# A change to a kernel

A Trainium2 kernel in Tile for eight cores. Each change is traced through the code before it is run; then its result is given, and at the end why.

## The reference

~~~python
import numpy as np
import jax
import jax.numpy as jnp
def _softmax(x, axis=-1):
    return jax.nn.softmax(x, axis=axis)
def _gelu(x):
    return jax.nn.gelu(x, approximate=True)
def _silu(x):
    return jax.nn.silu(x)
def _sigmoid(x):
    return jax.nn.sigmoid(x)
def _layernorm(x, axis=-1, eps=1e-05):
    m = jnp.mean(x, axis=axis, keepdims=True)
    v = jnp.var(x, axis=axis, keepdims=True)
    return (x - m) / jnp.sqrt(v + eps)
def _scatter_add(tgt, idx, src, axis=0):
    return tgt.at[idx].add(src)
def _segment_sum(src, seg, n):
    return jax.ops.segment_sum(src, seg, n)
kernel_name = 'mk_adj_preln_d2_adj_r2_4a18cd'
def setup_float32(seed: int=0):
    np.random.seed(seed)
    _w = jnp.asarray
    def _rec_inputs():
        import jax
        import jax.numpy as jnp
        _gk = jax.random.key(0)
        x = -0.0005207 + 1.001 * jax.random.normal(jax.random.fold_in(_gk, 1), (2048, 256), jnp.float32)
        _w = (1.0 + jnp.arange(2048, dtype=jnp.float32)) ** (-0.5)
        _w = _w / _w.mean()
        _pij = jnp.clip(0.0078125 * _w[:, None] * _w[None, :], 0.0, 1.0)
        _a = jax.random.uniform(jax.random.fold_in(_gk, 2), (2048, 2048)) < _pij
        _af = _a.astype(jnp.float32)
        adj = _af
        return (x, adj)
    x, adj = _rec_inputs()
    def _L0_gnn_setup():
        import jax, jax.numpy as jnp
        import numpy as np
        N = 2048
        INPUT_DIM = 256
        KEY_DIM = 64
        OUT_DIM = 256
        N_HEADS = 8
        IDENTITY_BIAS = 0.01
        MASK_VAL = 1e+16
        def _xavier(key, shape, gain=np.sqrt(2.0)):
            std = gain * np.sqrt(2.0 / (shape[-2] + shape[-1]))
            return jax.random.normal(key, shape, dtype=jnp.float32) * np.float32(std)
        key = jax.random.key(0)
        kx, ka, kk, kq, kv, ko = jax.random.split(key, 6)
        node_matrix = jax.random.normal(kx, (N, INPUT_DIM), dtype=jnp.float32)
        adjacency_matrix = jax.random.bernoulli(ka, 0.01, (N, N)).astype(jnp.float32)
        Wks = _xavier(kk, (N_HEADS, INPUT_DIM, KEY_DIM))
        Wqs = _xavier(kq, (N_HEADS, INPUT_DIM, KEY_DIM))
        Wvs = _xavier(kv, (N_HEADS, INPUT_DIM, KEY_DIM))
        Wo = _xavier(ko, (N_HEADS, KEY_DIM, OUT_DIM))
        return {'node_matrix': node_matrix, 'adjacency_matrix': adjacency_matrix, 'Wks': Wks, 'Wqs': Wqs, 'Wvs': Wvs, 'Wo': Wo}
    _L0_gnn_all = _L0_gnn_setup()
    _L0_gnn_in = {k: v for k, v in _L0_gnn_all.items() if k in ('Wks', 'Wqs', 'Wvs', 'Wo')}
    del _L0_gnn_all
    def _L1_gnn_setup():
        import jax, jax.numpy as jnp
        import numpy as np
        EPS = 1e-08
        key = jax.random.key(0)
        k1, k2, k3, k4 = jax.random.split(key, 4)
        N, IN, OUT = (4096, 256, 256)
        x = jax.random.normal(k1, (N, IN), dtype=jnp.float32)
        adj = jax.random.uniform(k2, (N, N), dtype=jnp.float32)
        W = jax.random.normal(k3, (OUT, IN), dtype=jnp.float32) * (1.0 / np.sqrt(IN))
        b = jax.random.normal(k4, (OUT,), dtype=jnp.float32) * 0.01
        return {'x': x, 'adj': adj, 'W': W, 'b': b}
    _L1_gnn_all = _L1_gnn_setup()
    _L1_gnn_in = {k: v for k, v in _L1_gnn_all.items() if k in ('W', 'b')}
    del _L1_gnn_all
    return {'x': x, 'adj': adj, 'L0_gnn_Wks': _L0_gnn_in['Wks'], 'L0_gnn_Wqs': _L0_gnn_in['Wqs'], 'L0_gnn_Wvs': _L0_gnn_in['Wvs'], 'L0_gnn_Wo': _L0_gnn_in['Wo'], 'L1_gnn_W': _L1_gnn_in['W'], 'L1_gnn_b': _L1_gnn_in['b']}
def reference_float32(x, adj, L0_gnn_Wks, L0_gnn_Wqs, L0_gnn_Wvs, L0_gnn_Wo, L1_gnn_W, L1_gnn_b):
    import jax
    import jax.numpy as jnp
    def _L0_gnn_ref(node_matrix, adjacency_matrix, Wks, Wqs, Wvs, Wo):
        import jax, jax.numpy as jnp
        import numpy as np
        N = 2048
        INPUT_DIM = 256
        KEY_DIM = 64
        OUT_DIM = 256
        N_HEADS = 8
        IDENTITY_BIAS = 0.01
        MASK_VAL = 1e+16
        def _xavier(key, shape, gain=np.sqrt(2.0)):
            std = gain * np.sqrt(2.0 / (shape[-2] + shape[-1]))
            return jax.random.normal(key, shape, dtype=jnp.float32) * np.float32(std)
        n = node_matrix.shape[0]
        kd = Wks.shape[-1]
        eye = jnp.eye(n, dtype=node_matrix.dtype)
        adj = jnp.maximum(adjacency_matrix, eye)
        q = jnp.einsum('nd,hdk->hnk', node_matrix, Wqs)
        k = jnp.einsum('nd,hdk->hnk', node_matrix, Wks)
        v = jnp.einsum('nd,hdk->hnk', node_matrix, Wvs)
        scores = jnp.einsum('hqk,hmk->hqm', q, k) * kd ** (-0.5)
        scores = scores + IDENTITY_BIAS * eye - MASK_VAL * (1.0 - adj)
        att = jax.nn.softmax(scores, axis=-1)
        return jnp.einsum('hqm,hmk,hko->qo', att, v, Wo)
    def _L1_gnn_ref(x, adj, W, b):
        import jax, jax.numpy as jnp
        import numpy as np
        EPS = 1e-08
        deg = adj.sum(axis=1)
        dis = (deg + EPS) ** (-0.5)
        a_norm = dis[:, None] * adj * dis[None, :]
        h = a_norm @ x
        return h @ W.T + b
    h = jnp.maximum(_layernorm(x, axis=-1), 0.0)
    x = x + _L0_gnn_ref(h, adj, L0_gnn_Wks, L0_gnn_Wqs, L0_gnn_Wvs, L0_gnn_Wo)
    h = jnp.maximum(_layernorm(x, axis=-1), 0.0)
    x = x + _L1_gnn_ref(h, adj, L1_gnn_W, L1_gnn_b)
    return x
_drawn_inputs = setup_float32
def setup_float32(seed=0):
    import zlib
    import numpy as np
    out = dict(_drawn_inputs(seed))
    spreads = {}
    factors = {'L1_gnn_b': 8.0}
    for name, (base, spread) in spreads.items():
        noise = np.random.default_rng([zlib.crc32(name.encode()), seed]).standard_normal(out[name].shape)
        drawn = base * np.exp(spread * noise) if base else spread * noise
        out[name] = jnp.asarray(drawn.astype(out[name].dtype))
    for name, factor in factors.items():
        out[name] = (out[name] * factor).astype(out[name].dtype)
    return out
def setup_inputs():
    return {k: jnp.asarray(v).astype(jnp.bfloat16) for k, v in setup_float32(0).items()}
def reference(**inputs):
    out = reference_float32(**{k: v.astype(jnp.float32) for k, v in inputs.items()})
    return jax.tree.map(lambda v: v.astype(jnp.bfloat16), out)
~~~

## The kernel

This version passes the check below.

~~~python
import math
import concourse.bass as bass
from concourse import mybir
BF = mybir.dt.bfloat16
F32 = mybir.dt.float32
ACT = mybir.ActivationFunctionType
ALU = mybir.AluOpType
GROUPS = [list(range(8))]
N, D, H, KD = 2048, 256, 8, 64
ROWS = 256
NP = 4
VW = KD + 1
POOL_MASKS = (6, 9, 12, 15, 18, 21, 24)
VC = 2 * 2 * VW
def input_shard_spec():
    rows = ("core_a", "core_b", "hbm")
    return {"x": (rows, None), "adj": (rows, None)}
def kernel(tc, ins, outs):
    nc = tc.nc
    out = outs[0]
    x_d, adj_d = ins["x"], ins["adj"]
    wk_d, wq_d, wv_d, wo_d = (ins["L0_gnn_" + k] for k in ("Wks", "Wqs", "Wvs", "Wo"))
    w_d, b_d = ins["L1_gnn_W"], ins["L1_gnn_b"]
    pid = nc.vector.partition_id()
    nc.scalar.preload_act_table_set("natural_log_exp_and_others")
    with (
        tc.sbuf_pool(name="const", bufs=1) as cp,
        tc.sbuf_pool(name="work", bufs=3) as wp,
        tc.psum_pool(name="psum", bufs=1) as pp,
    ):
        kr = [cp.tile([128, 8, ROWS], BF, name=f"kr{i}") for i in range(NP)]
        vr = [cp.tile([128, 8, VC], BF, name=f"vr{i}") for i in range(NP)]
        hr = [cp.tile([128, 8, D + 2], BF, name=f"hr{i}") for i in range(2)]
        recs = cp.tile([128, 2, NP, 2], F32, name="recs")
        ones = cp.tile([128, 1], BF, name="ones")
        half = cp.tile([128, 1], F32, name="half")
        orr = [cp.tile([128, 8, D], BF, name=f"orr{i}") for i in range(2)]
        shared = [*kr, *vr, *hr, *orr]
        x_sb = cp.tile([128, 2, D], BF, name="x_sb")
        wl = {nm: cp.tile([128, H, 2 * KD], BF, name="w" + nm) for nm in "kqv"}
        lnd = cp.tile([128, 4], F32, name="lnd")
        wl2 = {nm: cp.tile([128, 2, 2 * KD], BF, name="w2" + nm) for nm in "kq"}
        wr = {nm: [cp.tile([128, 2, n], BF, name=f"r{nm}{n}") for n in (128, 384)] for nm in "kq"}
        adj_sb = [cp.tile([128, N], BF, name=f"adj{t}") for t in range(2)]
        wo_sb = cp.tile([128, NP, D], BF, name="wo_sb")
        w_sb = cp.tile([128, 2, D], BF, name="w_sb")
        b_sb = cp.tile([128, D], BF, name="b_sb")
        ident = cp.tile([128, 128], BF, name="ident")
        eyeb = cp.tile([128, 128], BF, name="eyeb")
        eps = cp.tile([128, 2], F32, name="eps")
        ks = [cp.tile([128, ROWS], BF, name=f"ks{i}") for i in range(NP)]
        vs = cp.tile([128, NP, 2, 2, VW], BF, name="vs")
        qz = [cp.tile([128, 2, 2, 128], BF, name=f"qz{c}") for c in range(NP)]
        hn = cp.tile([128, 2, D], BF, name="hn")
        hT = [cp.tile([128, 2, 128], BF, name=f"hT{t}") for t in range(2)]
        AT = [cp.tile([128, 16, 128], BF, name=f"AT{t}") for t in range(2)]
        raw = cp.tile([128, 2, 128], BF, name="raw")
        delta = cp.tile([128, 2, 128], BF, name="delta")
        minus = cp.tile([128, 1], BF, name="minus")
        deg = cp.tile([128, 2], F32, name="deg")
        dis = cp.tile([128, 2], F32, name="dis")
        wT = cp.tile([128, 2, D], BF, name="wT")
        xb = cp.tile([128, 2, D], F32, name="xb")
        gT = cp.tile([128, 2, 2, 128], BF, name="gT")
        def load_w(nm, src, eng, h0, h1):
            dst = wl2[nm] if h1 == 2 else wl[nm]
            eng.dma_start(out=dst[:, 0:h1 - h0, :], in_=src[h0:h1, :, :].rearrange("h (p i) k -> p h (i k)", i=2))
        def reorder_w(nm, part, eng):
            src, n = ((wl2[nm], 2), (wl[nm], 6))[part]
            eng.tensor_copy(out=wr[nm][part][:].rearrange("p i (h k) -> p h i k", h=n),
                            in_=src[:, 0:n, :].rearrange("p h (i k) -> p h i k", i=2))
        def load_adj(t):
            nc.sync.dma_start(out=adj_sb[t][:], in_=adj_d[t * 128:(t + 1) * 128, :])
        def hold(t):
            nc.gpsimd.memset(t, 0.0)
        def layernorm_stats(src, name):
            st = wp.tile([128, 6], F32, name="st" + name)
            nc.vector.bn_stats(st[:], src)
            mv = wp.tile([128, 2], F32, name="mv" + name)
            nc.vector.bn_aggr(mv[:], st[:])
            return mv
        def rsqrt(dst, src, eps_ap):
            ln = wp.tile(list(src.shape), F32, name="ln")
            nc.scalar.activation(ln[:], src, ACT.Ln, bias=eps_ap)
            nc.scalar.activation(dst, ln[:], ACT.Exp, scale=-0.5)
        def slow_rows(t, gather):
            bias = wp.tile([128, N], F32, name="slow_bias", bufs=1)
            adjm = wp.tile([128, N], BF, name="slow_adj", bufs=1)
            nc.vector.tensor_copy(out=adjm[:], in_=adj_sb[t][:])
            own = bass.ds(pid * ROWS + t * 128, 128)
            nc.vector.tensor_tensor(out=adjm[:, own], in0=adjm[:, own], in1=ident[:], op=ALU.max)
            nc.vector.tensor_scalar(out=bias[:], in0=adjm[:], scalar1=-1.0, scalar2=1e16, op0=ALU.add, op1=ALU.mult)
            eye = wp.tile([128, 128], F32, name="slow_eye", bufs=1)
            nc.vector.tensor_scalar_mul(out=eye[:], in0=ident[:], scalar1=0.01)
            nc.vector.tensor_tensor(out=bias[:, own], in0=bias[:, own], in1=eye[:], op=ALU.add)
            x1 = pp.tile([128, D], F32, name="slow_x1", tag="tr")
            nc.tensor.matmul(x1[:], ident[:], x_sb[:, t, :], start=True, stop=False)
            for c in range(NP):
                att = wp.tile([128, 2, KD], BF, name="slow_att")
                for hh in range(2):
                    S = wp.tile([128, N], F32, name="slow_s", bufs=1)
                    for j in range(4):
                        ps = pp.tile([128, 512], F32, name="slow_sc", tag="sc", bufs=3)
                        nc.tensor.matmul(ps[:], qz[c][:, t, hh, :], kr[c][:, 2 * j:2 * j + 2, :].rearrange("p r q -> p (r q)"), start=True, stop=True)
                        cols = slice(512 * j, 512 * j + 512)
                        nc.vector.scalar_tensor_tensor(out=S[:, cols], in0=ps[:], scalar=KD ** -0.5, in1=bias[:, cols],
                                                       op0=ALU.mult, op1=ALU.add)
                    top = wp.tile([128, 1], F32, name="slow_top")
                    nc.vector.tensor_reduce(out=top[:], in_=S[:], axis=mybir.AxisListType.X, op=ALU.max)
                    neg = wp.tile([128, 1], F32, name="slow_neg")
                    nc.vector.tensor_scalar_mul(out=neg[:], in0=top[:], scalar1=-1.0)
                    p = wp.tile([128, N], BF, name="slow_p", bufs=1)
                    nc.scalar.activation(p[:], S[:], ACT.Exp, bias=neg[:])
                    pT = wp.tile([128, 16, 128], BF, name="slow_pt", bufs=1)
                    for g in range(2):
                        tp = pp.tile([128, 8, 128], BF, name="slow_tp", tag="sc", bufs=3)
                        for k in range(8):
                            nc.tensor.transpose(tp[:, k, :], p[:, (8 * g + k) * 128:(8 * g + k + 1) * 128], ident[:])
                        nc.vector.tensor_copy(out=pT[:, 8 * g:8 * g + 8, :], in_=tp[:])
                    a = pp.tile([128, VW], F32, name="slow_av", tag="av")
                    for kt in range(16):
                        o = ((kt % 2) * 2 + hh) * VW
                        nc.tensor.matmul(a[:], pT[:, kt, :], vr[c][:, kt // 2, o:o + VW], start=kt == 0, stop=kt == 15)
                    rec = wp.tile([128, 1], F32, name="slow_rec")
                    nc.vector.reciprocal(rec[:], a[:, KD:VW])
                    nc.vector.tensor_scalar_mul(out=att[:, hh, :], in0=a[:, 0:KD], scalar1=rec[:])
                tp = pp.tile([128, 128], BF, name="slow_atp", tag="sc", bufs=3)
                nc.tensor.transpose(tp[:], att[:].rearrange("p h k -> p (h k)"), ident[:])
                attT = wp.tile([128, 128], BF, name="slow_attT")
                nc.vector.tensor_copy(out=attT[:], in_=tp[:])
                nc.tensor.matmul(x1[:], attT[:], wo_sb[:, c, :], start=False, stop=c == 3)
            mv = layernorm_stats(x1[:], "s")
            ln = wp.tile([128, 1], F32, name="slow_ln")
            nc.scalar.activation(ln[:], mv[:, 1:2], ACT.Ln, bias=eps[:, 0:1])
            sc = wp.tile([128, 1], F32, name="slow_rs")
            nc.scalar.activation(sc[:], ln[:], ACT.Exp, scale=-0.5, bias=lnd[:, 2 + t:3 + t])
            xm = wp.tile([128, D], F32, name="slow_xm")
            nc.vector.tensor_scalar(out=xm[:], in0=x1[:], scalar1=mv[:, 0:1], scalar2=0.0, op0=ALU.subtract, op1=ALU.max)
            h1 = wp.tile([128, D + 2], BF, name="slow_h1")
            nc.vector.memset(h1[:, D:D + 2], 0.0)
            nc.vector.tensor_scalar_mul(out=h1[:, 0:D], in0=xm[:], scalar1=sc[:])
            gather(hr[t], h1[:])
            nc.vector.tensor_tensor(out=xb[:, t, :], in0=x1[:], in1=b_sb[:], op=ALU.add)
        with (
            tc.collective(replica_groups=GROUPS, shared_outs=[t[:] for t in shared], sems=len(shared)) as cc,
            tc.manual_schedule(),
        ):
            sem = {id(t): s for t, s in zip(shared, cc.sems)}
            def gather(dst, src):
                inc = cc.remote_dma_broadcast_einops(dst[:], src, remote_sem=sem[id(dst)], repeat="R p f -> S p R f")
                cc.wait_inc(sem[id(dst)], inc, acquire=[dst[:]])
            def warm_up(n, src, tag):
                ps = pp.tile([128, 128], F32, name="warm", tag=tag, bufs=3 if tag == "sc" else 1)
                for _ in range(n):
                    nc.tensor.matmul(ps[:], src, src, start=True, stop=True)
            nc.sync.dma_start(out=x_sb[:], in_=x_d[:, :].rearrange("(t p) d -> p t d", p=128))
            load_w("k", wk_d, nc.scalar, 0, 2)
            load_w("q", wq_d, nc.scalar, 0, 2)
            load_adj(0)
            load_w("k", wk_d, nc.sync, 2, 8)
            load_w("v", wv_d, nc.scalar, 0, 8)
            nc.gpsimd.memset(ones[:], 1.0)
            nc.gpsimd.memset(half[:], -0.5)
            nc.gpsimd.memset(minus[:], -1.0)
            nc.vector.memset(eps[:, 0:1], 1e-5)
            nc.vector.memset(eps[:, 1:2], 1e-8)
            nc.gpsimd.memset(ident[:], 0.0)
            nc.gpsimd.affine_select(out=ident[:], in_=ident[:], compare_op=ALU.not_equal, fill=1.0, base=0,
                                    pattern=[[-1, 128]], channel_multiplier=1)
            nc.vector.memset(qz[0][:], 0.0)
            nc.gpsimd.memset(vs[:], 1.0)
            for c in range(1, NP):
                nc.gpsimd.memset(qz[c][:], 0.0)
            nc.gpsimd.tensor_scalar(out=eyeb[:], in0=ident[:], scalar1=math.exp(0.01), scalar2=0.0, op0=ALU.mult, op1=ALU.add)
            mvs = [layernorm_stats(x_sb[:, t, :], f"a{t}") for t in range(2)]
            rss = []
            for t in range(2):
                rs = wp.tile([128, 1], F32, name=f"rs{t}")
                rsqrt(rs[:], mvs[t][:, 1:2], eps[:, 0:1])
                rss.append(rs)
            for t in range(2):
                nc.vector.tensor_scalar(out=hn[:, t, :], in0=x_sb[:, t, :], scalar1=mvs[t][:, 0:1], scalar2=rss[t][:],
                                        op0=ALU.subtract, op1=ALU.mult)
            reorder_w("k", 0, nc.vector)
            warm_up(30, qz[0][:, 0, 0, :], "sc")
            for t in range(2):
                hp = pp.tile([128, 2, 128], BF, name="hp", tag="sc", bufs=3)
                for i in range(2):
                    nc.tensor.transpose(hp[:, i, :], hn[:, t, i::2], ident[:])
                nc.vector.tensor_scalar_max(out=hT[t][:], in0=hp[:], scalar1=0.0)
            def project(nm, c):
                ps = pp.tile([128, ROWS], F32, name="pj" + nm, tag="av" if nm == "k" else "tr")
                for t in range(2):
                    for i in range(2):
                        nc.tensor.matmul(ps[:, t * 128:(t + 1) * 128], wr[nm][c > 0][:, i, max(c - 1, 0) * 128:max(c, 1) * 128],
                                         hT[t][:, i, :], start=i == 0, stop=i == 1)
                return ps
            def project_k(c, eng):
                ps = project("k", c)
                if eng is nc.scalar:
                    eng.copy(ks[c][:], ps[:])
                else:
                    eng.tensor_copy(out=ks[c][:], in_=ps[:])
            def project_q(c):
                ps = project("q", c)
                for hh in range(2):
                    r = slice(hh * 64, hh * 64 + 64)
                    nc.vector.tensor_copy(out=qz[c][r, :, hh, :], in_=ps[r, :].rearrange("p (t q) -> p t q", t=2))
            def transpose_adj(t, k0, n, tag, eng):
                ps = pp.tile([128, n, 128], BF, name="tp", tag=tag, bufs=3 if tag == "sc" else 1)
                for k in range(n):
                    nc.tensor.transpose(ps[:, k, :], adj_sb[t][:, (k0 + k) * 128:(k0 + k + 1) * 128], ident[:])
                dst = AT[t][:, k0:k0 + n, :]
                if eng is nc.scalar:
                    eng.copy(dst, ps[:])
                else:
                    eng.tensor_copy(out=dst, in_=ps[:])
            def diagonal(t):
                return AT[t][:, bass.ds(pid * 2 + t, 1), :]
            def patch_adj(t):
                nc.vector.tensor_copy(out=raw[:, t:t + 1, :], in_=diagonal(t))
                nc.vector.tensor_tensor(out=diagonal(t), in0=raw[:, t:t + 1, :], in1=eyeb[:].unsqueeze(1), op=ALU.max)
            def project_v(t, tag):
                ps = pp.tile([128, H, KD], F32, name="vp", tag=tag, bufs=3)
                for i in range(2):
                    nc.tensor.matmul(ps[:], hT[t][:, i, :], wl["v"][:, :, i * KD:(i + 1) * KD],
                                     start=i == 0, stop=i == 1)
                return ps
            def store_v(ps, t, eng):
                dst, src = vs[:, :, t, :, 0:KD], ps[:].rearrange("p (c h) k -> p c h k", c=NP)
                if eng is nc.scalar:
                    eng.copy(dst, src)
                else:
                    eng.tensor_copy(out=dst, in_=src)
            def send_v(c):
                gather(vr[c], vs[:, c, :, :, :].rearrange("p t h w -> p (t h w)"))
            def send_k(c):
                gather(kr[c], ks[c][:])
            def count_degrees(t):
                nc.vector.tensor_tensor(out=delta[:, t:t + 1, :], in0=diagonal(t), in1=raw[:, t:t + 1, :], op=ALU.subtract)
                ps = pp.tile([128, 1], F32, name="dg", tag="tr")
                for kt in range(16):
                    nc.tensor.matmul(ps[:], AT[t][:, kt, :], ones[:], start=kt == 0, stop=False)
                nc.tensor.matmul(ps[:], delta[:, t, :], minus[:], start=False, stop=True)
                nc.vector.tensor_copy(out=deg[:, t:t + 1], in_=ps[:])
            reorder_w("q", 0, nc.vector)
            project_k(0, nc.scalar)
            send_k(0)
            hold(wl["q"][0:1, 0, 0:1])
            load_w("q", wq_d, nc.sync, 2, 8)
            transpose_adj(0, 0, 8, "sc", nc.scalar)
            reorder_w("k", 1, nc.vector)
            project_q(0)
            transpose_adj(0, 8, 8, "sc", nc.vector)
            project_k(1, nc.scalar)
            project_k(2, nc.scalar)
            store_v(project_v(0, "sc"), 0, nc.scalar)
            vp1 = project_v(1, "sc")
            patch_adj(0)
            store_v(vp1, 1, nc.vector)
            send_k(1)
            send_v(0)
            send_v(1)
            send_k(2)
            steps = [(t, c, g) for t in range(2) for c in range(NP) for g in range(4)]
            P, av, atT, wo = {}, {}, {}, {}
            def pieces(s):
                return [slice(0, 4)] if s < 31 else [slice(0, 2), slice(2, 4)]
            def scores(s):
                t, c, g = steps[s]
                ps = pp.tile([128, 4, 2, 128], F32, name="sc", tag="sc", bufs=3)
                for k in range(4):
                    kt = 4 * g + k
                    nc.tensor.matmul(ps[:, k, :, :], kr[c][:, kt // 2, (kt % 2) * 128:(kt % 2) * 128 + 128], qz[c][:, t, :, :],
                                     start=True, stop=True)
                p = wp.tile([128, 4, 2, 128], BF, name="p", bufs=11)
                for k in pieces(s):
                    nc.scalar.activation(p[:, k], ps[:, k], ACT.Exp, scale=KD ** -0.5)
                P[s] = p
            def mask(s):
                t, c, g = steps[s]
                p = P[s]
                m = AT[t][:, 4 * g:4 * g + 4, :].unsqueeze(2).broadcast_to([128, 4, 2, 128])
                for k in pieces(s):
                    eng = nc.gpsimd if s in POOL_MASKS else nc.vector
                    eng.tensor_tensor(out=p[:, k], in0=p[:, k], in1=m[:, k], op=ALU.mult)
            def values(s):
                t, c, g = steps[s]
                p = P.pop(s)
                if g == 0:
                    av[t, c] = pp.tile([128, 2, VW], F32, name="av", tag="av")
                a = av[t, c]
                for k in range(4):
                    kt = 4 * g + k
                    for hh in range(2):
                        o = ((kt % 2) * 2 + hh) * VW
                        nc.tensor.matmul(a[:, hh, :], p[:, k, hh, :], vr[c][:, kt // 2, o:o + VW],
                                         start=kt == 0 and hh == 0, stop=kt == 15, skip_group_check=True)
            def normalise(t, c):
                a = av.pop((t, c))
                rec = recs[:, t, c, :].unsqueeze(2)
                nc.vector.reciprocal(rec, a[:, :, KD:VW])
                att = wp.tile([128, 2, KD], BF, name="att")
                nc.vector.tensor_tensor(out=att[:], in0=a[:, :, 0:KD], in1=rec.broadcast_to([128, 2, KD]), op=ALU.mult)
                atT[t, c] = att
            def transpose_att(t, c):
                last = t == 1 and c == 3
                tp = pp.tile([128, 128], BF, name="atp", tag="sc" if last else "tr", bufs=3 if last else 1)
                nc.tensor.transpose(tp[:], atT[t, c][:].rearrange("p h k -> p (h k)"), ident[:])
                attT = wp.tile([128, 128], BF, name="attT", bufs=5)
                nc.vector.tensor_copy(out=attT[:], in_=tp[:])
                atT[t, c] = attT
            def project_out(t, cs):
                if t not in wo:
                    wo[t] = pp.tile([128, D], F32, name="wo", tag="tr")
                    if t == 1:
                        nc.tensor.matmul(wo[t][:], ident[:], x_sb[:, t, :], start=True, stop=False)
                for c in cs:
                    nc.tensor.matmul(wo[t][:], atT[t, c][:], wo_sb[:, c, :], start=t == 0 and c == 0, stop=c == 3)
                if t == 0:
                    x1 = wp.tile([128, D], F32, name="x1")
                    nc.vector.tensor_tensor(out=x1[:], in0=wo[t][:], in1=x_sb[:, t, :], op=ALU.add)
                    wo[t] = x1
            row = {}
            def row_stats(t):
                row[t] = layernorm_stats(wo[t][:], "b")
            def row_scale(t):
                mv = row[t]
                sc = wp.tile([128, 1], F32, name="sc1")
                if t == 0:
                    ve = wp.tile([128, 1], F32, name="ve")
                    nc.gpsimd.tensor_tensor(out=ve[:], in0=mv[:, 1:2], in1=eps[:, 0:1], op=ALU.add)
                    nc.gpsimd.tensor_tensor(out=ve[:], in0=ve[:], in1=half[:], op=ALU.pow)
                    nc.gpsimd.tensor_tensor(out=sc[:], in0=ve[:], in1=dis[:, 0:1], op=ALU.mult)
                else:
                    ln = wp.tile([128, 1], F32, name="lnv")
                    nc.scalar.activation(ln[:], mv[:, 1:2], ACT.Ln, bias=eps[:, 0:1])
                    nc.scalar.activation(sc[:], ln[:], ACT.Exp, scale=-0.5, bias=lnd[:, 2 + t:3 + t])
                xm = wp.tile([128, D], F32, name="xm")
                nc.vector.tensor_scalar(out=xm[:], in0=wo[t][:], scalar1=mv[:, 0:1], scalar2=0.0, op0=ALU.subtract, op1=ALU.max)
                h1 = wp.tile([128, D + 2], BF, name="h1")
                nc.vector.memset(h1[:, D + 1:D + 2], 0.0)
                low = wp.tile([128, 8], F32, name="low")
                rec = recs[:, t, :, :].rearrange("p c h -> p (c h)")
                nc.vector.tensor_scalar(out=low[:], in0=rec, scalar1=1e20, scalar2=None, op0=ALU.is_lt)
                good = wp.tile([128, 8], F32, name="good")
                nc.vector.scalar_tensor_tensor(out=good[:], in0=rec, scalar=1e-30, in1=low[:], op0=ALU.is_gt, op1=ALU.mult,
                                               accum_out=h1[:, D:D + 1])
                row[t] = xm, sc, h1
            def row_send(t):
                xm, sc, h1 = row[t]
                nc.vector.tensor_scalar_mul(out=h1[:, 0:D], in0=xm[:], scalar1=sc[:])
                gather(hr[t], h1[:])
                nc.vector.tensor_copy(out=diagonal(t), in_=raw[:, t:t + 1, :])
                (nc.vector if t else nc.gpsimd).tensor_tensor(out=xb[:, t, :], in0=wo[t][:], in1=b_sb[:], op=ALU.add)
            def degree_scales():
                nc.gpsimd.tensor_tensor(out=lnd[:, 0:2], in0=deg[:], in1=eps[:, 1:2].broadcast_to([128, 2]), op=ALU.add)
                nc.gpsimd.tensor_tensor(out=dis[:], in0=lnd[:, 0:2], in1=half[:].broadcast_to([128, 2]), op=ALU.pow)
            def log_scales():
                nc.scalar.activation(lnd[:, 2:4], dis[:], ACT.Ln)
            G = {}
            def spread(kh, it, Rs):
                if it not in G:
                    G[it] = pp.tile([128, 2, 128], F32, name="gps", tag="sc", bufs=3)
                for R in Rs:
                    for d in range(2):
                        nc.tensor.matmul(G[it][:, d, :], hr[kh][:, R, d * 128:(d + 1) * 128], AT[it][:, 2 * R + kh, :],
                                         start=kh == 0 and R == 0 and d == 0, stop=kh == 1 and R == 7,
                                         skip_group_check=True)
            def transpose_w():
                ps = pp.tile([128, 2, D], BF, name="wtp", tag="av")
                for o in range(2):
                    for d in range(2):
                        nc.tensor.transpose(ps[:, d, o * 128:(o + 1) * 128], w_sb[:, o, d * 128:(d + 1) * 128], ident[:])
                nc.vector.tensor_copy(out=wT[:], in_=ps[:])
            extra = {}
            def at(s, *fns):
                extra.setdefault(s, []).extend(fns)
            def load_adj1():
                hold(adj_sb[1][0:1, 0:1])
                load_adj(1)
            def late_loads():
                hold(wo_sb[0:1, 0, 0:1])
                nc.sync.dma_start(out=wo_sb[:], in_=wo_d[:, :, :].rearrange("(c h2) k o -> (h2 k) c o", h2=2))
                hold(w_sb[0:1, 0, 0:1])
                nc.sync.dma_start(out=w_sb[:], in_=w_d[:, :].rearrange("(t p) d -> p t d", p=128))
                hold(b_sb[0:1, 0:1])
                nc.sync.dma_start(out=b_sb[:], in_=b_d[:].unsqueeze(0).broadcast_to([128, D]))
            at(0, lambda: reorder_w("q", 1, nc.vector), load_adj1)
            at(2, lambda: project_q(1))
            at(2, lambda: project_k(3, nc.vector))
            at(2, lambda: send_k(3), lambda: send_v(2), lambda: send_v(3), late_loads)
            at(3, lambda: project_q(2))
            at(4, lambda: project_q(3))
            for j in range(4):
                at(12 + j, lambda j=j: transpose_adj(1, 4 * j, 4, "tr", nc.vector))
            at(16, lambda: patch_adj(1))
            at(5, lambda: count_degrees(0))
            at(17, lambda: count_degrees(1))
            at(18, degree_scales)
            at(33, log_scales)
            def when(s):
                n = s + (7 if s < 4 else 6 if s < 8 else 5 if s < 24 else 4 if s < 28 else 3 if s < 31 else 2)
                return n + 1 if s % 4 == 0 and 0 < s < 28 else n + (s == 28)
            order = {}
            for s in range(32):
                order.setdefault(when(s), []).append(s)
            last = max(order)
            for t in range(2):
                for c in range(NP):
                    e = when(16 * t + 4 * c + 3)
                    at(e, lambda t=t, c=c: normalise(t, c))
                    if t == 1 and c == 3:
                        at(e, lambda: transpose_att(1, 3), lambda: project_out(1, [3]), lambda: row_stats(1), lambda: row_scale(1),
                           lambda: row_send(1))
                        continue
                    at(e + 1, lambda t=t, c=c: transpose_att(t, c))
                    if c == 2 and t == 1:
                        at(e + 2, lambda t=t: project_out(t, [0, 1, 2]))
                    if c == 3:
                        at(e + 2, lambda t=t: project_out(t, [0, 1, 2, 3]))
                        at(e + 3, lambda t=t: row_stats(t), lambda t=t: row_scale(t))
                        at(e + 5, lambda t=t: row_send(t))
            for s in range(last + 1):
                if s < 32:
                    scores(s)
                if 2 <= s < 34:
                    mask(s - 2)
                for v in order.get(s, ()):
                    values(v)
                for f in extra.get(s, ()):
                    f()
            transpose_w()
            for it in range(2):
                spread(0, it, range(8))
            warm_up(14, ident[:], "av")
            def drain(t, sums):
                nc.vector.tensor_copy(out=gT[:, t, :, :], in_=sums)
            def finish(t, w_tag, send):
                ops = pp.tile([128, D], F32, name="ops", tag=w_tag, bufs=1)
                for d in range(2):
                    nc.tensor.matmul(ops[:], gT[:, t, d, :], wT[:, d, :], start=d == 0, stop=d == 1)
                ob = wp.tile([128, D], BF, name="ob")
                nc.vector.scalar_tensor_tensor(out=ob[:], in0=ops[:], scalar=dis[:, t:t + 1], in1=xb[:, t, :],
                                               op0=ALU.mult, op1=ALU.add)
                send(orr[t], ob[:])
            def store(t, eng):
                eng.dma_start(out=out[:, :].rearrange("(r t p) d -> t p r d", t=2, p=128)[t], in_=orr[t][:])
            spread(1, 0, range(8))
            drain(0, G[0][:])
            spread(1, 1, range(5))
            finish(0, "av", gather)
            spread(1, 1, range(5, 8))
            drain(1, G[1][:])
            finish(1, "tr", gather)
            for t in range(2):
                store(t, nc.sync)
            cnt = pp.tile([128, 8], F32, name="cnt", tag="av")
            for t in range(2):
                nc.tensor.matmul(cnt[0:1, :], ones[:], hr[t][:, :, D], start=t == 0, stop=t == 1)
            total = wp.tile([1, 1], F32, name="total")
            nc.vector.tensor_reduce(out=total[:], in_=cnt[0:1, :], axis=mybir.AxisListType.X, op=ALU.add)
            bad = wp.tile([1, 1], mybir.dt.int32, name="bad")
            nc.vector.tensor_scalar(out=bad[:], in0=total[:], scalar1=8.0 * N - 0.5, scalar2=None, op0=ALU.is_lt)
        ET = mybir.EngineType
        flag = nc.values_load(bad[0:1, 0:1], engines=(ET.PE, ET.DVE, ET.Activation, ET.Pool, ET.SP), min_val=0, max_val=1)
        with tc.If(flag != 0, preferred_fallthrough_block=False):
            with tc.collective(replica_groups=GROUPS, shared_outs=[t[:] for t in (*hr, *orr)], sems=4) as cc:
                sem = {id(t): q for t, q in zip((*hr, *orr), cc.sems)}
                def gather(dst, src):
                    inc = cc.remote_dma_broadcast_einops(dst[:], src, remote_sem=sem[id(dst)], repeat="R p f -> S p R f")
                    cc.wait_inc(sem[id(dst)], inc, acquire=[dst[:]])
                for t in range(2):
                    slow_rows(t, gather)
                gs = pp.tile([128, 2, 2, 128], F32, name="gps", tag="sc", bufs=3)
                for it in range(2):
                    for kh in range(2):
                        for R in range(8):
                            for d in range(2):
                                nc.tensor.matmul(gs[:, it, d, :], hr[kh][:, R, d * 128:(d + 1) * 128], AT[it][:, 2 * R + kh, :],
                                                 start=it == 0 and kh == 0 and R == 0 and d == 0, stop=kh == 1 and R == 7,
                                                 skip_group_check=True)
                for t in range(2):
                    drain(t, gs[:, t, :, :])
                    finish(t, "av", gather)
                    store(t, nc.scalar)
~~~

## The check

Each version is built for the chip and then run in the instruction-level simulator with its race detector on. The run must end, and the outputs must be finite and agree with the reference within bounds. A version can fail by a data race, a semaphore race, a deadlock, NaN or inf, wrong values, a read of memory that it has not written, or a refusal by the build. The simulator fills memory that was never written with NaN and refuses most reads of bytes that still belong to an earlier tile. Tile gives a tile its slot at its first write; tiles of one tag take their slots in the order in which the code first writes them, while other ready work may be reordered; a deadlock over slots is found when the kernel is built.

## Change 1, to the kernel above

~~~diff
--- before.py
+++ after.py
@@ -10,7 +10,7 @@
 ROWS = 256
 NP = 4
 VW = KD + 1
-POOL_MASKS = (6, 9, 12, 15, 18, 21, 24)
+POOL_MASKS = (6, 9, 11, 14, 17, 20, 23)
 VC = 2 * 2 * VW
 def input_shard_spec():
     rows = ("core_a", "core_b", "hbm")
@@ -189,7 +189,7 @@
                     nc.tensor.transpose(hp[:, i, :], hn[:, t, i::2], ident[:])
                 nc.vector.tensor_scalar_max(out=hT[t][:], in0=hp[:], scalar1=0.0)
             def project(nm, c):
-                ps = pp.tile([128, ROWS], F32, name="pj" + nm, tag="av" if nm == "k" else "tr")
+                ps = pp.tile([128, ROWS], F32, name="pj" + nm, tag="av" if nm == "k" or c == 2 else "tr")
                 for t in range(2):
                     for i in range(2):
                         nc.tensor.matmul(ps[:, t * 128:(t + 1) * 128], wr[nm][c > 0][:, i, max(c - 1, 0) * 128:max(c, 1) * 128],
@@ -206,20 +206,24 @@
                 for hh in range(2):
                     r = slice(hh * 64, hh * 64 + 64)
                     nc.vector.tensor_copy(out=qz[c][r, :, hh, :], in_=ps[r, :].rearrange("p (t q) -> p t q", t=2))
-            def transpose_adj(t, k0, n, tag, eng):
-                ps = pp.tile([128, n, 128], BF, name="tp", tag=tag, bufs=3 if tag == "sc" else 1)
+            def transpose_adj(t, k0, n, eng, pieces=1):
+                ps = pp.tile([128, n, 128], BF, name="tp", tag="sc", bufs=3)
                 for k in range(n):
                     nc.tensor.transpose(ps[:, k, :], adj_sb[t][:, (k0 + k) * 128:(k0 + k + 1) * 128], ident[:])
-                dst = AT[t][:, k0:k0 + n, :]
-                if eng is nc.scalar:
-                    eng.copy(dst, ps[:])
-                else:
-                    eng.tensor_copy(out=dst, in_=ps[:])
+                m = n // pieces
+                for j in range(pieces):
+                    dst, src = AT[t][:, k0 + j * m:k0 + (j + 1) * m, :], ps[:, j * m:(j + 1) * m, :]
+                    if eng is nc.scalar:
+                        eng.copy(dst, src)
+                    else:
+                        eng.tensor_copy(out=dst, in_=src)
             def diagonal(t):
                 return AT[t][:, bass.ds(pid * 2 + t, 1), :]
             def patch_adj(t):
                 nc.vector.tensor_copy(out=raw[:, t:t + 1, :], in_=diagonal(t))
                 nc.vector.tensor_tensor(out=diagonal(t), in0=raw[:, t:t + 1, :], in1=eyeb[:].unsqueeze(1), op=ALU.max)
+            def patch_delta(t):
+                nc.vector.tensor_tensor(out=delta[:, t:t + 1, :], in0=diagonal(t), in1=raw[:, t:t + 1, :], op=ALU.subtract)
             def project_v(t, tag):
                 ps = pp.tile([128, H, KD], F32, name="vp", tag=tag, bufs=3)
                 for i in range(2):
@@ -237,7 +241,6 @@
             def send_k(c):
                 gather(kr[c], ks[c][:])
             def count_degrees(t):
-                nc.vector.tensor_tensor(out=delta[:, t:t + 1, :], in0=diagonal(t), in1=raw[:, t:t + 1, :], op=ALU.subtract)
                 ps = pp.tile([128, 1], F32, name="dg", tag="tr")
                 for kt in range(16):
                     nc.tensor.matmul(ps[:], AT[t][:, kt, :], ones[:], start=kt == 0, stop=False)
@@ -248,10 +251,10 @@
             send_k(0)
             hold(wl["q"][0:1, 0, 0:1])
             load_w("q", wq_d, nc.sync, 2, 8)
-            transpose_adj(0, 0, 8, "sc", nc.scalar)
+            transpose_adj(0, 0, 8, nc.scalar)
             reorder_w("k", 1, nc.vector)
             project_q(0)
-            transpose_adj(0, 8, 8, "sc", nc.vector)
+            transpose_adj(0, 8, 8, nc.vector)
             project_k(1, nc.scalar)
             project_k(2, nc.scalar)
             store_v(project_v(0, "sc"), 0, nc.scalar)
@@ -387,17 +390,17 @@
                 hold(b_sb[0:1, 0:1])
                 nc.sync.dma_start(out=b_sb[:], in_=b_d[:].unsqueeze(0).broadcast_to([128, D]))
             at(0, lambda: reorder_w("q", 1, nc.vector), load_adj1)
-            at(2, lambda: project_q(1))
-            at(2, lambda: project_k(3, nc.vector))
-            at(2, lambda: send_k(3), lambda: send_v(2), lambda: send_v(3), late_loads)
-            at(3, lambda: project_q(2))
-            at(4, lambda: project_q(3))
-            for j in range(4):
-                at(12 + j, lambda j=j: transpose_adj(1, 4 * j, 4, "tr", nc.vector))
-            at(16, lambda: patch_adj(1))
-            at(5, lambda: count_degrees(0))
-            at(17, lambda: count_degrees(1))
-            at(18, degree_scales)
+            at(1, lambda: project_k(3, nc.vector))
+            at(2, lambda: project_q(1), lambda: send_k(3), lambda: send_v(2), lambda: send_v(3), late_loads)
+            at(4, lambda: project_q(2))
+            at(5, lambda: patch_delta(0))
+            at(6, lambda: project_q(3))
+            at(9, lambda: count_degrees(0))
+            at(12, lambda: transpose_adj(1, 0, 16, nc.vector, 4))
+            at(15, lambda: patch_adj(1))
+            at(16, lambda: patch_delta(1))
+            at(18, lambda: count_degrees(1))
+            at(19, degree_scales)
             at(33, log_scales)
             def when(s):
                 n = s + (7 if s < 4 else 6 if s < 8 else 5 if s < 24 else 4 if s < 28 else 3 if s < 31 else 2)
@@ -414,13 +417,13 @@
                         at(e, lambda: transpose_att(1, 3), lambda: project_out(1, [3]), lambda: row_stats(1), lambda: row_scale(1),
                            lambda: row_send(1))
                         continue
-                    at(e + 1, lambda t=t, c=c: transpose_att(t, c))
+                    at(e + (1 if t and c == 2 else 2), lambda t=t, c=c: transpose_att(t, c))
                     if c == 2 and t == 1:
                         at(e + 2, lambda t=t: project_out(t, [0, 1, 2]))
                     if c == 3:
-                        at(e + 2, lambda t=t: project_out(t, [0, 1, 2, 3]))
-                        at(e + 3, lambda t=t: row_stats(t), lambda t=t: row_scale(t))
-                        at(e + 5, lambda t=t: row_send(t))
+                        at(e + 3, lambda t=t: project_out(t, [0, 1, 2, 3]))
+                        at(e + 4, lambda t=t: row_stats(t), lambda t=t: row_scale(t))
+                        at(e + 6, lambda t=t: row_send(t))
             for s in range(last + 1):
                 if s < 32:
                     scores(s)
~~~

### Trace

1. Hunks in order.
 - `POOL_MASKS`: tiles 11, 14, 17, 20, 23 move from the vector engine to gpsimd; 12, 15, 18, 21, 24 move back. Touches `p`, `AT`.
 - `project`: tag "av" also for c == 2, so `project_q(2)` changes PSUM slot.
 - `transpose_adj`: tag argument dropped, always "sc" with bufs=3; evacuation in `pieces` copies.
 - `patch_delta` is split out of `count_degrees`; touches `delta`, `raw`, `AT`.
 - The two `transpose_adj(0, ...)` calls lose their tag.
 - The `at` table: `project_k(3)` at 1, `project_q` at 2, 4, 6, `patch_delta` at 5 and 16, `count_degrees` at 9 and 18, one 16-block `transpose_adj(1, ...)` at 12, `patch_adj(1)` at 15, `degree_scales` at 19.
 - The attention epilogue: `transpose_att` at e+2 except (1,2); the t=0 `project_out`, row and send steps one later.

2. The clock of `when`. Values run at when(0)=7, when(3)=10, when(4)=11, when(6)=12, when(7)=13, when(8)=14, when(11)=16, when(12)=18, when(15)=20, when(16)=22, when(19)=24, when(20)=26, when(23)=28, when(24)=29, when(27)=31, when(28)=32, when(31)=33, so `last`=33. Hence e is 10, 13, 16, 20 for t=0 and 24, 28, 31, 33 for t=1.

3. Pool masks. `eng.tensor_tensor(out=p[:, k], in0=p[:, k], in1=m[:, k], op=ALU.mult)` has only SBUF operands, as gpsimd requires; PSUM is not named. mask(s) is issued at s+2: 11 at 13 with values at 16, 14 at 16 with values at 19, 17 at 19 with values at 22, 20 at 22 with values at 26, 23 at 25 with values at 28. Each mask precedes its reader in code, and Tile makes the semaphore from the `p` access. With 11 `p` slots, p(15) needs values(4), issued at 11; p(31) needs values(20), issued at 26. Closed.

4. Can gpsimd order close a cycle? From step 19 to 26 its queue is mask(17)@19, `degree_scales`@19, mask(20)@22, `row_scale(0)`@24, mask(23)@25, the send of `hr[0]`@26, xb@26. `degree_scales` waits for the vector copy of `dg` at 18. That waits for PE at 18, whose earlier values are s=12 and 13, masked on the vector engine, plus older ones. `row_scale(0)` waits for `row_stats(0)` at 24, hence `project_out(0)` at 23 and PE values up to s=18; of those only 17 and earlier Pool masks are needed, and they stand before it. Every edge points back in code order.

5. The "av" slot, one bank. New sequence: project_k(0), project_k(1), project_k(2), project_k(3)@1, project_q(2)@4, av(0,0)@7. `ps` for q is [128,256] fp32 = 1024 B, inside the bank. project_k(3) needs the scalar copy of `ks[2]`, which precedes exp(0) on that engine. project_q(2) needs the vector copy to `ks[3]`@1. av(0,0) needs both `qz[2]` copies@4. Later, normalise(0,0)@10 precedes av(0,1)@11, and this pattern is unaltered. Closed.

6. Are `qz` and `kr` in time? scores(4) reads `qz[1]`, written at 2; scores(8) reads `qz[2]`, written at 4; scores(12) reads `qz[3]`, written at 6, and `kr[3]`, sent at 2 after `ks[3]` at 1. The weights: `reorder_w("q", 1)` stays at 0, ahead of all three; `reorder_w("k", 1)` is before the loop and ahead of project_k(3). The sends keep the order k3, v2, v3, one semaphore each. No read before its write.

7. The "tr" slot, one bank. Sequence: project_q(0), project_q(1)@2, project_q(3)@6, dg(0)@9, atp(0,0)@12, atp(0,1)@15, dg(1)@18, atp(0,2)@18, atp(0,3)@22, wo0@23, atp(1,0)@26, atp(1,1)@30, atp(1,2)@32, wo1@33. At 18, `at(18, count_degrees(1))` is registered ahead of the epilogue, so dg(1) is copied to `deg` before atp(0,2) is first written. wo0 is read out to `x1` inside `project_out`. No tile of the tag stays open across another: wo1 opens after atp(1,2) is copied, and atp(1,3) uses "sc". Closed.

8. The "sc" tag. Suspicion: does the 16-block tile outgrow its slot? 16*128*2 = 4096 B, equal to the score tile 4*2*128*4 = 4096 B: two banks per slot, six for the tag, plus "av" and "tr" = eight. Each transpose is 256 B, eight to a bank, so none crosses. Every transpose is of unit step and even length and starts on a 4-byte boundary, so by the Trainium skill (PSUM) its 2-byte elements land at their own addresses.

9. Slot cycle at step 12. scores(12) occupies one slot, then the adjacency tile takes the slot of scores(10), freed by exp(10). scores(13) takes that of 11, scores(14) that of 12, scores(15) that of the adjacency tile, freed by four vector copies at 12. Before those copies the vector queue holds mask(10), which needs exp(10), and earlier work only; nothing there needs scores(13) or later. PE at 12 runs scores(12) and then values(6), needing Pool mask(6)@8, ahead of the adjacency transposes. No cycle. The input `adj_sb[1]` is loaded at step 0.

10. The piecewise copies. m = 16//4 = 4; j=0..3 write `AT[1]` blocks 0-3, 4-7, 8-11, 12-15 from the same blocks of `ps`; all 16 are written. With pieces=1, m=8 gives `k0:k0+8` as before. A piece of 1024 B lies in a single bank. Could the vector engine read a bank while TensorE writes it? Same-bank pairs are serialised by Tile's tracker, while PE in the second bank and the vector engine in the first are allowed. The parameter `pieces` shadows the later function only inside this body. All three calls match the new signature.

11. `delta`. `patch_delta(0)`@5 reads `raw` and `diagonal(0)` written by `patch_adj(0)` before the loop; `count_degrees(0)`@9 reads it. For t=1: copies 12, patch 15, delta 16, degrees 18; the first mask over `AT[1]` is mask(16) at 18. `deg` is full before `degree_scales`@19; `dis` is read at 24, and `lnd[:, 2:4]` is written by `log_scales` at 33, registered ahead of row_scale(1). `row_send(0)` restores `raw` at 26, after mask(15)@17 and the degrees at 9. All subtraction inputs are SBUF tiles starting at partition 0, so no quadrant mismatch arises. Values are unchanged.

12. Late epilogue. `att` has 3 slots: normalise at 10, 13, 16, 20, transposes at 12, 15, 18, 22, so at most one is pending. `attT` has 5: four held until 23, the next at 26. project_out(0)@23 follows transposes up to 22. For t=1: 26, 30, 32, then project_out(1,[0,1,2])@33, registered ahead of the (1,3) chain. No key exceeds `last`=33, so nothing is dropped: row_send(0) is at 26.

13. Nothing failed. The riskiest new access is the two-bank adjacency tile in the score rotation at step 12; it is closed by its 4096 B size and by vector copies that depend only on earlier work. The second risk, project_q(2) in "av", is closed by when(0)=7. The forecast is that the check passes.

Verdict before the run: it passes the check (chance of passing: 94 in 100).

### Result

The version passed the check.

## Why change 1 passed

A near version gave wrong values:

~~~text
AssertionError: relative error 5.352296e-01 > 2e-2
assert 0.5352295804055712 < 0.02
~~~

From that version to this one:

~~~diff
--- before.py
+++ after.py
@@ -418,7 +418,7 @@
                            lambda: row_send(1))
                         continue
-                    at(e + 2, lambda t=t, c=c: transpose_att(t, c))
+                    at(e + (1 if t and c == 2 else 2), lambda t=t, c=c: transpose_att(t, c))
                     if c == 2 and t == 1:
-                        at(e + 3, lambda t=t: project_out(t, [0, 1, 2]))
+                        at(e + 2, lambda t=t: project_out(t, [0, 1, 2]))
                     if c == 3:
                         at(e + 3, lambda t=t: project_out(t, [0, 1, 2, 3]))
~~~

The schedule is a table: `at` files each call under a step, and `for s in range(last + 1)` runs only steps up to `last = max(order)`, 33. A call filed later is silently never issued.

The tightest entry is `project_out(1, [0, 1, 2])`. For t = 1, c = 2, `e = when(27)` is 31. The line `at(e + 2, ...)` puts it at 33, the last step, and `transpose_att(1, 2)` at e + 1 = 32. The (1, 3) chain is also at 33 but is registered afterwards, so the three earlier products enter `wo[1]` before `project_out(1, [3])` closes the sum.

The near version had `at(e + 3, ...)`, step 34. `project_out(1, [3])` then opened `wo[1]` itself, since `if t not in wo` holds, and added only `x_sb` and pair 3. Six of eight heads were missing for t = 1: finite and wrong, which fits the relative error of 5.352296e-01. The message does not name the call; the loop bound does. Its other differing line moved the transpose only to 33, still inside the loop and filed ahead of the (1, 3) chain, so the e + 3 line alone makes the fault.

The t = 0 calls, though one step later, end with `row_send(0)` at 26. The rule that decides comes from the code.

On a chip. No chip run of this version is shown, and a pass in the simulator leaves that open.

The trace in hindsight. Step 12 decided it: "No key exceeds `last`=33, so nothing is dropped". Recounted, the t = 1 calls of `transpose_att` and `project_out` fall at 26, 30, 32 and 33, and that bound is exactly what the near version crossed with 34. The last step ranked the adjacency tile and `project_q(2)` as the riskiest places instead, so the closest margin was closed but not singled out. The pass settles, for the simulator, the slot rotation of step 9 and the Pool order of step 4, which were argued from code order.

To carry over. When a change shifts calls in a step table, compute every shifted key, the latest ones first, and compare it with the bound of the loop that runs the table: a key one past `last` drops its call without an error.
